# A change to a kernel

A Trainium2 kernel in raw Bass for eight cores. Each change is traced through the code before it is run; then its result is given, and at the end why.

## The inputs

From the reference program:

~~~python
kernel_name = 'mk_lm_tower_d1_tok_ids2048_r4_8c0732'
~~~

The reference program's inputs, by name, type and shape, before any split over the cores:

~~~text
x: int32 [8, 256]
L0_tok_emb: float32 [12500, 75]
L0_tok_W: float32 [75, 512]
L0_tok_b: float32 [512]
L0_attn_Wq: float32 [512, 512]
L0_attn_Wk: float32 [512, 512]
L0_attn_Wv: float32 [512, 512]
L0_attn_Wo: float32 [512, 512]
L0_attn_lambda_q1: float32 [16]
L0_attn_lambda_k1: float32 [16]
L0_attn_lambda_q2: float32 [16]
L0_attn_lambda_k2: float32 [16]
L0_attn_subln_weight: float32 [32]
L0_ffn_w13: float32 [2816, 512]
L0_ffn_w2: float32 [512, 1408]
L0_ffn_norm_w: float32 [1408]
~~~

## The kernel

This version passes the check below. Parts that the changes do not touch are left out, as marked.

~~~python
import numpy as np
import concourse.bass as bass
from concourse import mybir
from concourse.alu_op_type import AluOpType as ALU
from contextlib import ExitStack
F32 = mybir.dt.float32
F32R = mybir.dt.float32r
BF16 = mybir.dt.bfloat16
I32 = mybir.dt.int32
ACT = mybir.ActivationFunctionType
AX = mybir.AxisListType
CORES = 8
T, D, E = 256, 512, 75
H, HD = 16, 16
VD = 2 * HD
F = 1408
P = 128
KD = D // P
KF = F // P
TT = T // P
HC = P // VD
NCH = H // HC
SR = 3 * VD
UNITS = TT * H
PAIRS = UNITS // 2
HH = H // 2
NORM_W = HH * VD
LAMBDA_INIT = 0.8 - 0.6 * float(np.exp(-0.3 * 12))
EPS = 1e-5
ROUND = 1.5 * 2.0 ** 23
CHUNKS = [(0, 512), (512, 512), (1024, 384)]
NC = len(CHUNKS)
HALF_BLOCKS = [range(KD // 2), range(KD // 2, KD)]
WARM_UPS = [9, 10, 3]
KEEP_UPS = 4
BUSY_PAIRS = (0, 7, 8, 10, 13, 14, 15)
SLOTS = 6
IQ_HALVES = [(0, 6), (6, KF)]
W2_PIECES = [(0, 3), (3, 6), (6, 9), (9, KF)]
VAR, RSTD, AMAX, SCALE, INV, MS, RMS, AMAX2, SCALE2, INV2 = range(10)
def schedule():
    jobs = [("WU", 0), ("VT", 0), ("EM", 0), ("EM", 1), ("WU", 1), ("LN", 0), ("LN", 1), ("XT", 0), ("XT", 1)]
    jobs += [("QK", 0), ("LM", 0), ("QK", 1), ("FS", 0), ("FS", 1), ("QK", 2), ("FS", 2), ("FS", 3), ("QK", 3), ("LM", 1)]
    jobs += [("FL", n) for n in range(4)]
    middle = {
        7: [("N1", (0, 0))], 8: [("N2", (0, 0))], 9: [("N3", (0, 0))], 10: [("AC", (0, 0))],
        11: [("NS", (0, 1)), ("N2", (0, 1))], 12: [("N3", (0, 1))], 13: [("AC", (0, 1))],
    }
    end = {
        0: [("V", (0, 0))], 1: [("V", (0, 1)), ("V", (1, 0))], 2: [("V", (1, 1))], 6: [("FS", 4), ("FS", 5), ("FL", 4)],
        7: [("NS", (0, 0))], 8: [("FL", 5), ("FS", 6), ("FS", 7), ("FL", 6), ("FL", 7)], 9: [("AT", (0, 0))],
        10: [("WO", (0, 0)), ("N1", (0, 1)), ("FS", 8), ("FS", 9), ("FL", 8)], 11: [("WO", (0, 1)), ("FL", 9)],
        12: [("AT", (0, 1)), ("FS", 10), ("FS", 11), ("FL", 10), ("FL", 11)], 13: [("WO", (0, 2)), ("WO", (0, 3))],
        15: [("N1", (1, 0)), ("L1", 0)], 16: [("NS", (1, 0)), ("N2", (1, 0)), ("F2", 0), ("L2", 0), ("F3", 0)], 17: [("N3", (1, 0)), ("L3", 0), ("AT", (1, 0))],
    }
    jobs += [("S", 0)]
    for t in range(PAIRS + 3):
        units = [u for u in (2 * t, 2 * t + 1) if u < UNITS]
        mixed = 1 <= t <= PAIRS
        jobs += [("S", u + 1) for u in units if u + 1 < UNITS]
        if units:
            jobs += [("MAX", units[0])]
        if mixed:
            jobs += [("RS", t - 1)]
        if units:
            jobs += [("MAX", units[1])]
        jobs += middle.get(t, [])
        if mixed:
            jobs += [("RT", t - 1), ("MIX", t - 1)]
        jobs += [("EXP", u) for u in units]
        if 2 <= t < PAIRS + 2:
            jobs += [("DT", t - 2)]
        if 3 <= t:
            jobs += [("AV", t - 3)]
        jobs += end.get(t, [])
    jobs += [("AC", (1, 0)), ("N1", (1, 1)), ("NS", (1, 1)), ("QT", 0), ("WO", (1, 0)), ("WO", (1, 1)), ("U1", (0, 0)), ("N2", (1, 1)), ("F2", 1),
             ("N3", (1, 1)), ("AT", (1, 1)), ("AC", (1, 1)), ("F3", 1), ("G1", (0, 0)), ("WO", (1, 2)), ("WO", (1, 3)), ("F2", 2),
             ("U3", (0, 0)), ("U1", (0, 1)), ("L1", 1), ("F3", 2), ("G1", (0, 1)), ("U3", (0, 1)), ("L2", 1), ("G2", (0, 0)), ("G3", (0, 0)), ("U1", (0, 2)), ("L3", 1), ("F2", 3), ("F3", 3),
             ("QT", 1), ("U3", (0, 2)), ("G1", (0, 2)), ("U1", (1, 0)), ("U3", (1, 0)), ("G2", (0, 1)), ("G2", (0, 2)), ("G3", (0, 1)), ("G3", (0, 2)),
             ("GA", (0, 0)), ("GA", (0, 1)), ("G1", (1, 0)), ("U1", (1, 1)), ("U3", (1, 1)), ("GA", (0, 2)), ("I1", 0), ("G1", (1, 1)),
             ("G2", (1, 0)), ("G3", (1, 0)), ("I2", (0, 0)), ("U1", (1, 2)), ("U3", (1, 2)), ("G1", (1, 2)),
             ("G2", (1, 1)), ("G3", (1, 1)), ("GA", (1, 0)), ("I2", (0, 1)), ("IT", (0, 0)), ("G2", (1, 2)), ("G3", (1, 2)), ("GA", (1, 1)),
             ("IT", (0, 1)), ("WU", 2), ("DN", (0, 0)), ("DN", (0, 1)), ("I1", 1),
             ("I2", (1, 0)), ("I2", (1, 1)), ("IT", (1, 0)), ("IT", (1, 1)), ("DN", (1, 0)), ("DN", (1, 1)), ("Y", 0), ("Y", 1)]
    return jobs
SCHEDULE = schedule()
PE_KINDS = ("VT", "EM", "XT", "QK", "V", "S", "DT", "AV", "AT", "WO", "QT", "U1", "U3", "IT", "DN")
FIXED_BANKS = {
    ("VT", 0): 6, ("EM", 0): 7, ("EM", 1): 6, ("XT", 0): 7, ("XT", 1): 6,
    ("V", 0): 6, ("V", 1): 7,
    ("AT", (0, 0)): 6, ("AT", (0, 1)): 6, ("WO", 0): 7, ("QT", 0): 6,
    ("AT", (1, 0)): 6, ("AT", (1, 1)): 3, ("WO", 1): 7, ("QT", 1): 3,
    ("U1", (0, 0)): 0, ("U3", (0, 0)): 1, ("U1", (0, 1)): 2, ("U3", (0, 1)): 6, ("U1", (0, 2)): 0, ("U3", (0, 2)): 1,
# ... lines 94 to 96 left out
BANK_OF_STAGE = {"AC": "AT", "G1": "U1", "G2": "U3", "L1": "WO", "Y": "DN"}
def banks_of(kind, n):
    if kind in BANK_OF_STAGE:
        return [FIXED_BANKS[BANK_OF_STAGE[kind], n]]
    if kind in ("S", "MAX", "EXP"):
        return [n % 3]
    if kind == "QK":
        return [(0, 4), (1, 5), (2, 3), (4, 5)][n]
    if kind == "DT":
        return [3]
    if kind == "AV":
        return [4 + (n // (HH // 2)) % 2]
    if kind in ("V", "WO", "DN"):
        return [FIXED_BANKS[kind, n[0]]]
    return [FIXED_BANKS[kind, n]] if (kind, n) in FIXED_BANKS else []
def half_of_pair(p):
    return divmod(p // (HH // 2), 2)
def need(eng, sem, value):
    if value > 0:
        eng.wait_ge(sem, value)
class Steps:
    def __init__(self, eng, sem):
        self.eng, self.sem, self.done = eng, sem, 0
    def __call__(self, ins):
        self.done += 1
        ins.then_inc(self.sem, 1)
        self.eng.wait_ge(self.sem, self.done)
def overlay(nc, first, then):
    def size(tensors):
        return sum(int(np.prod(shape[1:])) * mybir.dt.size(dt) for _, shape, dt in tensors)
    with ExitStack() as held:
        early = [held.enter_context(nc.sbuf_tensor(*x)) for x in first]
    rest = size(first) - size(then)
    if rest > 0:
        then = then + [(f"after_{then[-1][0]}", [P, rest // mybir.dt.size(F32)], F32)]
    return early, [nc.sbuf_tensor(*x) for x in then]
def build(nc, ids, emb, tok_w, tok_b, wq_t, wk_t, wv_t, wo_t, lams, subln, w13_t, w2_t, norm_w, out):
    scratch = nc.dram_tensor("qk_parts", (NCH, P, 4, T), F32, kind="Internal").ap()
    with ExitStack() as ctx:
        def sb(name, shape, dt=F32):
            return ctx.enter_context(nc.sbuf_tensor(name, shape, dt))
        def laid(first, then):
            early, late = overlay(nc, first, then)
            return early, [ctx.enter_context(x) for x in late]
        def sem(name):
            return ctx.enter_context(nc.semaphore(name))
        (w13_raw,), (w13_lo,) = laid([("w13_raw", [P, KD, 2 * F], F32)], [("w13_lo", [P, KD, 2 * F], F32R)])
        w13_hi = sb("w13_hi", [P, KD, 2 * F], F32R)
        (k_stack, q_stack), (w2_hi, iq, iq_t, inner_1, q_t_1, _) = laid(
            [("k_stack", [P, H, 2 * T], F32R), ("q_stack", [P, H, P], F32R)],
            [("w2_hi", [P, KF, D], F32R), ("iq", [P, F], BF16), ("iq_t", [P, KF, P], F32R), ("inner_1", [P, F], F32), ("q_t_1", [P, KD, P], F32R)])
        with ExitStack() as held:
            wqkv = held.enter_context(nc.sbuf_tensor("wqkv", [P, 3, KD, D], F32))
        with ExitStack() as held:
            w2_raw = held.enter_context(nc.sbuf_tensor("w2_raw", [P, KF, D], F32))
        w2_lo = sb("w2_lo", [P, KF, D], F32R)
        a_t = sb("a_t", [P, KD, P])
        (emb_w, x, vecs, vec_t), (probs, d_t, attn) = laid(
            [("emb_w", [E + 1, D], F32), ("x", [P, TT, D], F32), ("vecs", [P, TT, E], F32), ("vec_t", [E + 1, TT, P], F32)],
            [("probs", [P, SLOTS, 2, T], F32), ("d_t", [P, 2, 2, TT, P], F32), ("attn", [P, H, VD], F32)])
        (x_t, qk_parts), (inv_sum, ssq, rms, col, sum_sq, amax_3, q, relu, gated_0, q_t, _) = laid(
            [("x_t", [P, KD, T], F32), ("qk_parts_sb", [P, 2, 4, T], F32R)],
            [("inv_sum", [P, TT, H], F32), ("ssq", [P, TT, H], F32), ("rms", [P, TT, H], F32), ("ffn_col", [P, TT, 10], F32),
             ("sum_sq", [P, TT, NC], F32), ("amax_3", [P, TT, NC], F32), ("q", [P, D], BF16), ("relu", [P, 512], F32),
             ("gated", [P, F], F32), ("q_t", [P, KD, P], F32R)])
# ... lines 162 to 166 left out
        wo = sb("wo", [P, KD, D])
# ... lines 168 to 170 left out
        ident, ident_b = sb("ident", [P, P]), sb("ident_b", [P, P], BF16)
# ... lines 172 to 177 left out
        lam_in, lam_p = sb("lam_in", [P, 4, HD]), sb("lam_p", [P, 2, HD])
        lam_s, lam_e, neg_lam = sb("lam_s", [P, 2]), sb("lam_e", [P, 2]), sb("neg_lam", [P, 1])
        subln_col = sb("subln_col", [P, 1])
        bank = [ctx.enter_context(nc.psum_tensor(f"bank{n}", [P, 512], F32)) for n in range(8)]
        inner_of = [gated_0[:, :], inner_1[:, :]]
        squares = [bank[4 + half][:, NORM_W:2 * NORM_W].rearrange("p (h e) -> p h e", h=HH) for half in range(2)]
        idx_in, gathered, emb_w_in = sem("idx_in"), [sem("gathered0"), sem("gathered1")], sem("emb_w_in")
        w_in = [sem(f"w_in{n}") for n in range(4)]
        lam_in_ok, norm_in = sem("lam_in_ok"), sem("norm_in")
        w13_in, w2_in = [sem(f"w13_in{n}") for n in range(2 * NC)], [sem(f"w2_in{n}") for n in range(len(W2_PIECES))]
        ident_zero, ident_ok, ident_b_ok, memsets = sem("ident_zero"), sem("ident_ok"), sem("ident_b_ok"), sem("memsets")
        stack_zero = sem("stack_zero")
        lam_sums, lam_exp, lam_ok = sem("lam_sums"), sem("lam_exp"), sem("lam_ok")
        vec_turned, vec_t_ok, emb_done, h_ok = sem("vec_turned"), sem("vec_t_ok"), sem("emb_done"), sem("h_ok")
        var_ok, rstd_ok, x_ok, x_turned, x_t_ok = sem("var_ok"), sem("rstd_ok"), sem("x_ok"), sem("x_turned"), sem("x_t_ok")
        qk_done, qk_hi_ok, qk_lo_ok = sem("qk_done"), sem("qk_hi_ok"), sem("qk_lo_ok")
        qk_stored, stacked = [sem(f"qk_stored{c}") for c in range(NCH)], [[sem(f"stacked{i}{c}") for c in range(NCH)] for i in range(TT)]
        first_q_stacked = sem("first_q_stacked")
        v_done, v_ok = sem("v_done"), sem("v_ok")
        scored, max_ok, exp_ok, mixed_ok = sem("scored"), sem("max_ok"), sem("exp_ok"), sem("mixed_ok")
        rs_ok, rt_ok = sem("rs_ok"), sem("rt_ok")
# ... lines 199 to 209 left out
        def w13_piece(w, n):
            c0, w_ = CHUNKS[n // 2]
            return w[:, :, (n % 2) * F + c0:(n % 2) * F + c0 + w_]
        def w13_part(w, n):
            return w13_piece(w, n // 2)[:, (n % 2) * (KD // 2):(n % 2 + 1) * (KD // 2), :]
        def parts_of(c):
            return scratch[c].rearrange("(h s) x t -> x s h t", h=HC)
        def q_rows(r, c):
            return q_stack[r * VD:(r + 1) * VD, c * HC:(c + 1) * HC, :].bitcast(F32)
        block = ctx.enter_context(nc.Block())
        @block.sync
        def _(sp):
            sp.dma_start(idx[:, :], ids).then_inc(idx_in, 16)
            sp.dma_start(emb_w[0:E, :], tok_w).then_inc(emb_w_in, 16)
            sp.dma_start(emb_w[E:E + 1, :], tok_b).then_inc(emb_w_in, 16)
            for i in range(TT):
                sp.wait_ge(gathered[i], 16)
            for n, src in enumerate((wq_t, wk_t, wv_t)):
                sp.dma_start(wqkv[:, n, :, :], src.rearrange("(k p) e -> p k e", p=P)).then_inc(w_in[n], 16)
            for r in range(P // VD):
                sp.dma_start(subln_col[r * VD:(r + 1) * VD, :], subln).then_inc(lam_in_ok, 16)
            for n, lv in enumerate(lams):
                sp.dma_start(lam_in[:, n, :], lv.partition_broadcast(P)).then_inc(lam_in_ok, 16)
            def load_w13(n):
                sp.dma_start(w13_piece(w13_raw, n), w13_piece(w13_t.rearrange("(k p) f -> p k f", p=P), n)).then_inc(w13_in[n], 16)
            def load_q(i, c):
                for r, part in enumerate((0, 0, 2)):
                    sp.dma_start(q_rows(r, c), parts_of(c)[part][:, :, i * P:(i + 1) * P]).then_inc(stacked[i][c], 16)
            def load_k(c):
                for r, part in enumerate((1, 3, 1)):
                    for a in range(2):
                        rows = slice(r * VD + a * HD, r * VD + (a + 1) * HD)
                        sp.dma_start(k_stack[rows, c * HC:(c + 1) * HC, a * T:(a + 1) * T].bitcast(F32),
                                     parts_of(c)[part, a * HD:(a + 1) * HD]).then_inc(stacked[0][c], 16)
            def load_w2(n):
                k0, k1 = W2_PIECES[n]
                sp.dma_start(w2_raw[:, k0:k1, :], w2_t.rearrange("(k p) d -> p k d", p=P)[:, k0:k1, :]).then_inc(w2_in[n], 16)
            for n in range(2):
                load_w13(n)
            def store_parts(c):
                sp.wait_ge(qk_lo_ok, 2 * (c + 1))
                sp.dma_start(scratch[c], qk_parts[:, c % 2, :, :].bitcast(F32)).then_inc(qk_stored[c], 16)
            store_parts(0)
            sp.wait_ge(stack_zero, 1)
            for c in range(NCH):
                if c + 1 < NCH:
                    store_parts(c + 1)
                sp.wait_ge(qk_stored[c], 16)
                if c > 0:
                    load_q(0, c)
                load_k(c)
            for c in range(NCH):
                sp.wait_ge(scored, (c + 1) * HC)
                load_q(1, c)
                load_w13(2 + c)
                if c == 0:
                    sp.dma_start(wo[:, :, :], wo_t.rearrange("(k p) e -> p k e", p=P)).then_inc(w_in[3], 16)
            sp.dma_start(norm_b[:, :], norm_w.partition_broadcast(P)).then_inc(norm_in, 16)
            sp.wait_ge(qk_done, 2 * NCH)
            sp.wait_ge(v_done, TT)
            for n in range(len(W2_PIECES)):
                load_w2(n)
            for i in range(TT):
                sp.wait_ge(y_ok, i + 1)
                sp.dma_start(out[i * P:(i + 1) * P, :], h[:, i, :]).then_inc(y_stored[i], 16)
            for i in range(TT):
                sp.wait_ge(y_stored[i], 16)
        @block.gpsimd
        def _(pool):
            pool.memset(ident[:, :], 0.0).then_inc(ident_zero, 1)
            pool.wait_ge(ident_zero, 1)
            pool.affine_select(out=ident[:, :], in_=ident[:, :], compare_op=ALU.not_equal, fill=1.0,
                               base=0, pattern=[[-1, P]], channel_multiplier=1).then_inc(ident_ok, 1)
            pool.wait_ge(idx_in, 16)
            for i in range(TT):
                pool.indirect_dma_start(out=vecs[:, i, :], out_offset=None, in_=emb,
                                        in_offset=bass.IndirectOffsetOnAxis(ap=idx[:, i:i + 1], axis=0)).then_inc(gathered[i], 16)
            pool.wait_ge(ident_ok, 1)
            pool.tensor_copy(ident_b[:, :], ident[:, :]).then_inc(ident_b_ok, 1)
            pool.wait_ge(memsets, 1)
            def rsqrt(dst, src, n, ready, level, done):
                pool.wait_ge(ready, level)
                pool.tensor_tensor(dst, src, minus_half[:, 0:n], ALU.pow).then_inc(done, 1)
            for kind, n in SCHEDULE:
                if kind == "LN":
                    rsqrt(rstd[:, n:n + 1], var_eps[:, n:n + 1], 1, var_ok, n + 1, rstd_ok)
                elif kind == "N2":
                    i, half = n
                    heads = slice(half * HH, (half + 1) * HH)
                    rsqrt(rms[:, i, heads], ssq[:, i, heads], HH, ssq_ok, 2 * i + half + 1, rms_ok)
                elif kind == "L1":
                    rsqrt(col[:, n, RSTD:RSTD + 1], col[:, n, VAR:VAR + 1], 1, var2_ok, n + 1, rstd2_ok)
                elif kind == "I1":
                    rsqrt(col[:, n, RMS:RMS + 1], col[:, n, MS:MS + 1], 1, ms_ok, n + 1, rms2_ok)
                elif kind == "QK" and n == 0:
                    pool.wait_ge(qk_stored[0], 16)
                    for r, part in enumerate((0, 0, 2)):
                        pool.dma_start(q_rows(r, 0), parts_of(0)[part][:, :, 0:P]).then_inc(first_q_stacked, 16)
                elif kind == "FL":
                    pool.wait_ge(w13_hi_ok[n % 2], n // 2 + 1)
                    pool.tensor_tensor(w13_part(w13_lo, n), w13_part(w13_raw, n), w13_part(w13_hi, n).bitcast(F32),
                                       ALU.subtract).then_inc(w13_lo_ok, 1)
                elif kind == "F3":
                    k0, k1 = W2_PIECES[n]
                    pool.wait_ge(w2_hi_ok[n % 2], n // 2 + 1)
                    pool.tensor_tensor(w2_lo[:, k0:k1, :], w2_raw[:, k0:k1, :], w2_hi[:, k0:k1, :].bitcast(F32),
                                       ALU.subtract).then_inc(w2_lo_ok, 1)
                elif kind == "G3" and n[0] == 0:
                    c0, w = CHUNKS[n[1]]
                    if n[1] == 0:
                        pool.wait_ge(norm_in, 16)
                    pool.wait_ge(sums_ok, n[1] + 1)
                    pool.tensor_tensor(gated_0[:, c0:c0 + w], gated_0[:, c0:c0 + w], norm_b[:, c0:c0 + w], ALU.mult).then_inc(inner_ok, 1)
                elif kind == "G3" and n[1] < NC - 1:
                    c0, w = CHUNKS[n[1]]
                    pool.wait_ge(gated_ok, NC + n[1] + 1)
                    pool.tensor_tensor(inner_1[:, c0:c0 + w], gated_of[1][:, c0:c0 + w], norm_b[:, c0:c0 + w], ALU.mult).then_inc(inner_ok, 1)
        @block.scalar
        def _(act):
            activation = nc.scalar.activation
            for kind, n in SCHEDULE:
                b = [bank[k] for k in banks_of(kind, n)]
                if kind == "VT":
                    act.wait_ge(vec_turned, 1)
                    act.wait_ge(memsets, 2)
                    activation(vec_t[0:E, :, :], b[0][0:E, 0:T].rearrange("p (i t) -> p i t", i=TT), ACT.Copy).then_inc(vec_t_ok, 1)
                elif kind == "EM":
                    act.wait_ge(emb_done, n + 1)
                    activation(h[:, n, :], b[0][:, :], ACT.Copy, scale=float(np.sqrt(np.float32(D)))).then_inc(h_ok, 1)
                elif kind == "XT":
                    act.wait_ge(x_turned, n + 1)
                    activation(x_t[:, :, n * P:(n + 1) * P], b[0][:, :].rearrange("p (k t) -> p k t", k=KD), ACT.Copy).then_inc(x_t_ok, 1)
                elif kind == "QK":
                    act.wait_ge(qk_done, 2 * n + 1)
                    if n >= 2:
                        act.wait_ge(qk_stored[n - 2], 16)
                    activation(qk_parts[:, n % 2, 0, :], b[0][:, 0:T], ACT.Copy, scale=HD ** -0.5).then_inc(qk_hi_ok, 1)
                    act.wait_ge(qk_done, 2 * n + 2)
                    activation(qk_parts[:, n % 2, 1, :], b[1][:, 0:T], ACT.Copy).then_inc(qk_hi_ok, 1)
                elif kind == "V" and n[1] == 1:
                    act.wait_ge(v_done, n[0] + 1)
                    activation(v[:, n[0], :], b[0][:, :], ACT.Copy).then_inc(v_ok, 1)
                elif kind == "LM" and n == 1:
                    act.wait_ge(lam_sums, 1)
                    activation(lam_e[:, :], lam_s[:, :], ACT.Exp).then_inc(lam_exp, 1)
                elif kind == "EXP":
                    act.wait_ge(max_ok, n + 1)
                    if n == 0:
                        act.wait_ge(x_turned, TT)
                    need(act, d_turned, (n - SLOTS) // 2 + 1)
                    for a in range(2):
                        activation(probs[:, n % SLOTS, a, :], b[0][:, a * T:(a + 1) * T], ACT.Exp, bias=neg_max[:, n, a:a + 1],
                                   accum_out=sums[:, n, a:a + 1]).then_inc(exp_ok, 1)
                elif kind == "DT":
                    act.wait_ge(d_turned, n + 1)
                    need(act, av_done, n - 1)
                    activation(d_t[:, n % 2, :, :, :], b[0][:, :].rearrange("p (u j t) -> p u j t", u=2, j=TT), ACT.Copy).then_inc(d_t_ok, 1)
                elif kind == "NS":
                    i, half = n
# ... lines 369 to 395 left out
                elif kind == "G3":
                    i, c = n
                    c0, w = CHUNKS[c]
                    act.wait_ge(gated_ok, NC * i + c + 1)
                    activation(relu_of[(NC * i + c) % 2][:, 0:w], gated_of[i][:, c0:c0 + w], ACT.Square,
                               accum_out=sum_sq[:, i, c:c + 1]).then_inc(sums_ok, 1)
                elif kind == "I2":
                    i, half = n
# ... lines 404 to 406 left out
                    if n == (0, 0):
                        act.wait_ge(scored, UNITS)
                    activation(iq[:, k0 * P:k1 * P], inner_of[i][:, k0 * P:k1 * P], ACT.Copy, bias=-ROUND).then_inc(iq_ok, 1)
                elif kind == "IT":
                    i, half = n
# ... lines 412 to 414 left out
                    activation(iq_t[:, k0:k1, :], b[0][:, :].bitcast(BF16)[:, 0:(k1 - k0) * P].rearrange("p (k t) -> p k t", t=P),
                               ACT.Copy).then_inc(iq_t_ok, 1)
                elif kind == "FS" and n % 2 == 0:
                    act.wait_ge(w13_in[n // 2], 16)
                    activation(w13_part(w13_hi, n), w13_part(w13_raw, n), ACT.Copy).then_inc(w13_hi_ok[0], 1)
                elif kind == "F2" and n % 2 == 0:
                    k0, k1 = W2_PIECES[n]
                    act.wait_ge(w2_in[n], 16)
                    act.wait_ge(scored, H + k1)
                    activation(w2_hi[:, k0:k1, :], w2_raw[:, k0:k1, :], ACT.Copy).then_inc(w2_hi_ok[0], 1)
        @block.vector
        def _(dve):
            vec = nc.vector
            step = Steps(dve, dve_step)
            vec.memset(minus_half[:, :], -0.5).then_inc(memsets, 1)
            vec.memset(vec_t[:, :, :], 1.0).then_inc(memsets, 1)
            vec.memset(k_stack[:, :, :].bitcast(F32), 0.0).then_inc(stack_zero, 1)
            def c_(i, k):
                return col[:, i, k:k + 1]
            def mean_variance(i):
                step(vec.bn_stats(stats[:, i, :], h[:, i, :]))
                step(vec.bn_aggr(mv[:, i, :], stats[:, i, :]))
            for kind, n in SCHEDULE:
                b = [bank[k] for k in banks_of(kind, n)]
                if kind == "LN":
                    dve.wait_ge(h_ok, n + 1)
                    mean_variance(n)
                    vec.tensor_scalar(var_eps[:, n:n + 1], mv[:, n, 1:2], EPS, None, ALU.add).then_inc(var_ok, 1)
                    dve.wait_ge(rstd_ok, n + 1)
                    vec.tensor_scalar(x[:, n, :], h[:, n, :], mv[:, n, 0:1], rstd[:, n:n + 1], ALU.subtract, ALU.mult).then_inc(x_ok, 1)
                elif kind == "QK":
                    dve.wait_ge(qk_hi_ok, 2 * n + 1)
                    vec.scalar_tensor_tensor(out=qk_parts[:, n % 2, 2, :], in0=b[0][:, 0:T], scalar=HD ** -0.5,
                                             in1=qk_parts[:, n % 2, 0, :].bitcast(F32), op0=ALU.mult, op1=ALU.subtract).then_inc(qk_lo_ok, 1)
                    dve.wait_ge(qk_hi_ok, 2 * n + 2)
                    vec.tensor_tensor(qk_parts[:, n % 2, 3, :], b[1][:, 0:T], qk_parts[:, n % 2, 1, :].bitcast(F32),
                                      ALU.subtract).then_inc(qk_lo_ok, 1)
                elif kind == "LM" and n == 0:
                    dve.wait_ge(lam_in_ok, 16 * (len(lams) + P // VD))
                    step(vec.tensor_tensor(lam_p[:, :, :], lam_in[:, 0:4:2, :], lam_in[:, 1:4:2, :], ALU.mult))
                    vec.tensor_reduce(lam_s[:, :], lam_p[:, :, :], AX.X, ALU.add).then_inc(lam_sums, 1)
                    vec.tensor_scalar(subln_col[:, :], subln_col[:, :], 1.0 - LAMBDA_INIT, None, ALU.mult).then_inc(lam_ok, 1)
                elif kind == "LM":
                    dve.wait_ge(lam_exp, 1)
                    step(vec.tensor_tensor(neg_lam[:, :], lam_e[:, 1:2], lam_e[:, 0:1], ALU.subtract))
                    step(vec.tensor_scalar(neg_lam[:, :], neg_lam[:, :], -LAMBDA_INIT, None, ALU.add))
                elif kind == "MAX":
                    dve.wait_ge(scored, n + 1)
                    vec.tensor_reduce(neg_max[:, n, :], b[0][:, :].rearrange("p (a t) -> p a t", a=2), AX.X, ALU.max,
                                      negate=True).then_inc(max_ok, 1)
                elif kind == "RS":
                    dve.wait_ge(exp_ok, 4 * (n + 1))
                    us = slice(2 * n, 2 * n + 2)
                    vec.reciprocal(ratio[:, us], sums[:, us, 1]).then_inc(rs_ok, 1)
                elif kind == "RT":
                    dve.wait_ge(rs_ok, n + 1)
                    us = slice(2 * n, 2 * n + 2)
                    vec.scalar_tensor_tensor(out=ratio[:, us], in0=sums[:, us, 0], scalar=neg_lam[:, 0:1], in1=ratio[:, us],
                                             op0=ALU.mult, op1=ALU.mult).then_inc(rt_ok, 1)
                elif kind == "MIX":
                    dve.wait_ge(rt_ok, n + 1)
# ... lines 476 to 535 left out
                elif kind == "I1":
                    dve.wait_ge(sums_ok, NC * (n + 1))
                    step(vec.tensor_reduce(c_(n, MS), sum_sq[:, n, :], AX.X, ALU.add))
                    vec.tensor_scalar(c_(n, MS), c_(n, MS), 1.0 / F, EPS, ALU.mult, ALU.add).then_inc(ms_ok, 1)
                    step(vec.tensor_reduce(c_(n, AMAX2), amax_3[:, n, :], AX.X, ALU.max))
                    dve.wait_ge(rms2_ok, n + 1)
                    step(vec.tensor_scalar(c_(n, AMAX2), c_(n, AMAX2), c_(n, RMS), 1e-5, ALU.mult, ALU.max))
                    step(vec.reciprocal(c_(n, SCALE2), c_(n, AMAX2)))
                    vec.tensor_scalar(c_(n, INV2), c_(n, AMAX2), 1.0 / 127.0, None, ALU.mult)
                    step(vec.tensor_scalar(c_(n, SCALE2), c_(n, SCALE2), 127.0, c_(n, RMS), ALU.mult, ALU.mult))
                elif kind == "I2":
# ... lines 547 to 549 left out
                    step(vec.tensor_scalar(part, part, c_(i, SCALE2), 127.0, ALU.mult, ALU.min))
                    vec.tensor_scalar(part, part, -128.0, ROUND, ALU.max, ALU.add).then_inc(biased2_ok, 1)
                elif kind == "FS" and n % 2 == 1:
                    dve.wait_ge(w13_in[n // 2], 16)
                    vec.tensor_copy(w13_part(w13_hi, n), w13_part(w13_raw, n)).then_inc(w13_hi_ok[1], 1)
                elif kind == "F2" and n % 2 == 1:
                    k0, k1 = W2_PIECES[n]
                    dve.wait_ge(w2_in[n], 16)
                    dve.wait_ge(scored, H + k1)
                    vec.tensor_copy(w2_hi[:, k0:k1, :], w2_raw[:, k0:k1, :]).then_inc(w2_hi_ok[1], 1)
                elif kind == "Y":
                    dve.wait_ge(down_done, n + 1)
                    vec.scalar_tensor_tensor(out=h[:, n, :], in0=b[0][:, :], scalar=c_(n, INV2), in1=h[:, n, :],
                                             op0=ALU.mult, op1=ALU.add).then_inc(y_ok, 1)
        @block.tensor
        def _(pe):
            matmul, transpose = nc.tensor.matmul, nc.tensor.transpose
            def freed(kind, n):
                return {"VT": lambda: (vec_t_ok, 1), "EM": lambda: (h_ok, n + 1), "XT": lambda: (x_t_ok, n + 1),
                        "QK": lambda: (qk_lo_ok, 2 * (n + 1)), "V": lambda: (v_ok, n[0] + 1), "S": lambda: (exp_ok, 2 * (n + 1)),
                        "DT": lambda: (d_t_ok, n + 1), "AV": lambda: (ssq_ok, n // (HH // 2) + 1),
                        "AT": lambda: (a_t_ok, 2 * n[0] + n[1] + 1), "WO": lambda: (var2_ok, n[0] + 1), "QT": lambda: (q_t_ok, n + 1),
                        "U1": lambda: (relu_ok, NC * n[0] + n[1] + 1),
                        "U3": lambda: (gated_ok, NC * n[0] + n[1] + 1), "IT": lambda: (iq_t_ok, 2 * n[0] + n[1] + 1),
                        "DN": lambda: (y_ok, n[0] + 1)}[kind]()
            holder = {}
            for kind, n in SCHEDULE:
# ... lines 577 to 579 left out
                for k in banks_of(kind, n):
                    held = holder.get(k)
                    same_sum = held and kind == held[0] and (kind == "AV" and half_of_pair(n) == half_of_pair(held[1])
                                                             or kind in ("V", "WO", "DN") and n[0] == held[1][0])
                    if held and not same_sum:
                        pe.wait_ge(*freed(*held))
                    holder[k] = (kind, n)
                if kind == "WU":
                    if 0 in holder:
                        pe.wait_ge(*freed(*holder[0]))
                    pe.wait_ge(ident_ok, 1)
                    for _ in range(WARM_UPS[n]):
                        matmul(bank[0][:, 0:P], ident[:, :], ident[:, :], start=True, stop=True)
                elif kind == "VT":
                    pe.wait_ge(ident_ok, 1)
                    for i in range(TT):
                        pe.wait_ge(gathered[i], 16)
                        last = transpose(b[0][0:E, i * P:(i + 1) * P], vecs[:, i, :], ident[:, :])
                    last.then_inc(vec_turned, 1)
                elif kind == "EM":
                    pe.wait_ge(vec_t_ok, 1)
                    pe.wait_ge(emb_w_in, 32)
                    matmul(b[0][:, :], vec_t[:, n, :], emb_w[:, :], start=True, stop=True).then_inc(emb_done, 1)
                elif kind == "XT":
                    pe.wait_ge(x_ok, n + 1)
                    for k in range(KD):
                        last = transpose(b[0][:, k * P:(k + 1) * P], x[:, n, k * P:(k + 1) * P], ident[:, :])
                    last.then_inc(x_turned, 1)
                elif kind == "QK":
                    pe.wait_ge(x_t_ok, TT)
                    for a in range(2):
                        pe.wait_ge(w_in[a], 16)
                        for k in range(KD):
                            last = matmul(b[a][:, 0:T], wqkv[:, a, k, n * P:(n + 1) * P], x_t[:, k, :],
                                          start=(k == 0), stop=(k == KD - 1))
                        last.then_inc(qk_done, 1)
                elif kind == "V":
                    pe.wait_ge(w_in[2], 16)
                    i, half = n
                    for k in HALF_BLOCKS[half]:
                        last = matmul(b[0][:, :], x_t[:, k, i * P:(i + 1) * P], wqkv[:, 2, k, :], start=(k == 0), stop=(k == KD - 1))
                    if half == 1:
                        last.then_inc(v_done, 1)
                elif kind == "S":
                    i, hd = divmod(n, H)
                    if hd % HC == 0:
                        pe.wait_ge(stacked[i][hd // HC], 16 * (6 if n == 0 else 9 if i == 0 else 3))
                        if n == 0:
                            pe.wait_ge(first_q_stacked, 16 * 3)
                    matmul(b[0][:, :], q_stack[0:SR, hd, :], k_stack[0:SR, hd, :], start=True, stop=True).then_inc(scored, 1)
                elif kind == "DT":
                    for s in range(2):
                        u = 2 * n + s
                        pe.wait_ge(mixed_ok, u + 1)
                        for j in range(TT):
                            last = transpose(b[0][:, (s * TT + j) * P:(s * TT + j + 1) * P], probs[:, u % SLOTS, 0, j * P:(j + 1) * P], ident[:, :])
                    last.then_inc(d_turned, 1)
                elif kind == "AV":
                    pe.wait_ge(d_t_ok, n + 1)
                    pe.wait_ge(v_ok, TT)
                    pe.wait_ge(w13_hi_ok[0], 1)
                    for _ in range(KEEP_UPS if n not in BUSY_PAIRS else 0):
                        matmul(b[0][:, NORM_W:2 * NORM_W], w13_hi[:, 0, 0:P], w13_hi[:, 0, 0:NORM_W], start=True, stop=True)
# ... lines 643 to 649 left out
                elif kind == "AT":
                    i, half = n
                    pe.wait_ge(attn_ok, 2 * i + half + 1)
                    flat = attn[:, :, :].rearrange("p h e -> p (h e)")
                    for k in range(2):
# ... lines 655 to 699 left out
def kernel(**inputs):
# ... lines 701 to 715 left out
    d = {k: nc.dram_tensor(k, v.shape, mybir.dt.from_np(v.dtype), kind="ExternalInput").ap() for k, v in of_core[0].items()}
    out = nc.dram_tensor("h_out", (T, D), F32, kind="ExternalOutput").ap()
# ... lines 718 to 722 left out
~~~

## The check

Each version is built for the chip and then run in the instruction-level simulator with its race detector on. The run must end, and the outputs must be finite and agree with the reference within bounds. A version can fail by a data race, a semaphore race, a deadlock, NaN or inf, wrong values, a read of memory that it has not written, or a refusal by the build. The simulator fills memory that was never written with NaN and refuses most reads of bytes that still belong to an earlier tile. The race detector takes semaphore waits and drains, with what follows from them, as order. Queue order serves between TensorE's matmuls and transposes, except in the row-tile case below; on another engine it does not order a compute instruction's write after an earlier compute instruction's read, whatever the distance. It also counts as data races, when nothing orders them, two engines on one PSUM bank and 32-partition quadrant, reads included; two matmuls from different row tiles of one tiling mode into one bank and quadrant; and two Pool instructions in which different Q7 cores both read or both write the same 16 partitions, the cores being counted from each operand's start partition. A wait on an engine's compute instruction covers its earlier compute instructions. Most reads of SBUF or PSUM bytes last written under another tensor's name are refused, padding included.

## Change 1, to the kernel above

~~~diff
--- before.py
+++ after.py
@@ -40,14 +40,13 @@
 VAR, RSTD, AMAX, SCALE, INV, MS, RMS, AMAX2, SCALE2, INV2 = range(10)
 def schedule():
     jobs = [("WU", 0), ("VT", 0), ("EM", 0), ("EM", 1), ("WU", 1), ("LN", 0), ("LN", 1), ("XT", 0), ("XT", 1)]
-    jobs += [("QK", 0), ("LM", 0), ("QK", 1), ("FS", 0), ("FS", 1), ("QK", 2), ("FS", 2), ("FS", 3), ("QK", 3), ("LM", 1)]
-    jobs += [("FL", n) for n in range(4)]
+    jobs += [("QK", 0), ("LM", 0), ("QK", 1), ("LM", 1)]
     middle = {
         7: [("N1", (0, 0))], 8: [("N2", (0, 0))], 9: [("N3", (0, 0))], 10: [("AC", (0, 0))],
         11: [("NS", (0, 1)), ("N2", (0, 1))], 12: [("N3", (0, 1))], 13: [("AC", (0, 1))],
     }
     end = {
-        0: [("V", (0, 0))], 1: [("V", (0, 1)), ("V", (1, 0))], 2: [("V", (1, 1))], 6: [("FS", 4), ("FS", 5), ("FL", 4)],
+        0: [("V", (0, 0)), ("V", (0, 1))], 1: [("QK", 2), ("V", (1, 0))], 2: [("V", (1, 1)), ("FS", 0), ("FS", 1)], 3: [("QK", 3)], 4: [("FS", 2), ("FS", 3), ("FL", 0), ("FL", 1)], 5: [("FL", 2), ("FL", 3)], 6: [("FS", 4), ("FS", 5), ("FL", 4)],
         7: [("NS", (0, 0))], 8: [("FL", 5), ("FS", 6), ("FS", 7), ("FL", 6), ("FL", 7)], 9: [("AT", (0, 0))],
         10: [("WO", (0, 0)), ("N1", (0, 1)), ("FS", 8), ("FS", 9), ("FL", 8)], 11: [("WO", (0, 1)), ("FL", 9)],
         12: [("AT", (0, 1)), ("FS", 10), ("FS", 11), ("FL", 10), ("FL", 11)], 13: [("WO", (0, 2)), ("WO", (0, 3))],
@@ -87,7 +86,7 @@
 PE_KINDS = ("VT", "EM", "XT", "QK", "V", "S", "DT", "AV", "AT", "WO", "QT", "U1", "U3", "IT", "DN")
 FIXED_BANKS = {
     ("VT", 0): 6, ("EM", 0): 7, ("EM", 1): 6, ("XT", 0): 7, ("XT", 1): 6,
-    ("V", 0): 6, ("V", 1): 7,
+    ("V", 0): 3, ("V", 1): 6,
     ("AT", (0, 0)): 6, ("AT", (0, 1)): 6, ("WO", 0): 7, ("QT", 0): 6,
     ("AT", (1, 0)): 6, ("AT", (1, 1)): 3, ("WO", 1): 7, ("QT", 1): 3,
     ("U1", (0, 0)): 0, ("U3", (0, 0)): 1, ("U1", (0, 1)): 2, ("U3", (0, 1)): 6, ("U1", (0, 2)): 0, ("U3", (0, 2)): 1,
@@ -101,7 +100,7 @@
     if kind in ("S", "MAX", "EXP"):
         return [n % 3]
     if kind == "QK":
-        return [(0, 4), (1, 5), (2, 3), (4, 5)][n]
+        return [(4, 5), (6, 7), (4, 5), (7, 5)][n]
     if kind == "DT":
         return [3]
     if kind == "AV":
@@ -131,7 +130,6 @@
         then = then + [(f"after_{then[-1][0]}", [P, rest // mybir.dt.size(F32)], F32)]
     return early, [nc.sbuf_tensor(*x) for x in then]
 def build(nc, ids, emb, tok_w, tok_b, wq_t, wk_t, wv_t, wo_t, lams, subln, w13_t, w2_t, norm_w, out):
-    scratch = nc.dram_tensor("qk_parts", (NCH, P, 4, T), F32, kind="Internal").ap()
     with ExitStack() as ctx:
         def sb(name, shape, dt=F32):
             return ctx.enter_context(nc.sbuf_tensor(name, shape, dt))
@@ -142,8 +140,8 @@
             return ctx.enter_context(nc.semaphore(name))
         (w13_raw,), (w13_lo,) = laid([("w13_raw", [P, KD, 2 * F], F32)], [("w13_lo", [P, KD, 2 * F], F32R)])
         w13_hi = sb("w13_hi", [P, KD, 2 * F], F32R)
-        (k_stack, q_stack), (w2_hi, iq, iq_t, inner_1, q_t_1, _) = laid(
-            [("k_stack", [P, H, 2 * T], F32R), ("q_stack", [P, H, P], F32R)],
+        (k_split, q_all), (w2_hi, iq, iq_t, inner_1, q_t_1) = laid(
+            [("k_split", [P, NCH, 2, T], F32), ("q_all", [P, NCH, T], F32)],
             [("w2_hi", [P, KF, D], F32R), ("iq", [P, F], BF16), ("iq_t", [P, KF, P], F32R), ("inner_1", [P, F], F32), ("q_t_1", [P, KD, P], F32R)])
         with ExitStack() as held:
             wqkv = held.enter_context(nc.sbuf_tensor("wqkv", [P, 3, KD, D], F32))
@@ -154,8 +152,8 @@
         (emb_w, x, vecs, vec_t), (probs, d_t, attn) = laid(
             [("emb_w", [E + 1, D], F32), ("x", [P, TT, D], F32), ("vecs", [P, TT, E], F32), ("vec_t", [E + 1, TT, P], F32)],
             [("probs", [P, SLOTS, 2, T], F32), ("d_t", [P, 2, 2, TT, P], F32), ("attn", [P, H, VD], F32)])
-        (x_t, qk_parts), (inv_sum, ssq, rms, col, sum_sq, amax_3, q, relu, gated_0, q_t, _) = laid(
-            [("x_t", [P, KD, T], F32), ("qk_parts_sb", [P, 2, 4, T], F32R)],
+        (x_t,), (inv_sum, ssq, rms, col, sum_sq, amax_3, q, relu, gated_0, q_t) = laid(
+            [("x_t", [P, KD, T], F32)],
             [("inv_sum", [P, TT, H], F32), ("ssq", [P, TT, H], F32), ("rms", [P, TT, H], F32), ("ffn_col", [P, TT, 10], F32),
              ("sum_sq", [P, TT, NC], F32), ("amax_3", [P, TT, NC], F32), ("q", [P, D], BF16), ("relu", [P, 512], F32),
              ("gated", [P, F], F32), ("q_t", [P, KD, P], F32R)])
@@ -178,6 +176,7 @@
         lam_in, lam_p = sb("lam_in", [P, 4, HD]), sb("lam_p", [P, 2, HD])
         lam_s, lam_e, neg_lam = sb("lam_s", [P, 2]), sb("lam_e", [P, 2]), sb("neg_lam", [P, 1])
         subln_col = sb("subln_col", [P, 1])
+        half_mask = sb("half_mask", [P, 2])
         bank = [ctx.enter_context(nc.psum_tensor(f"bank{n}", [P, 512], F32)) for n in range(8)]
         inner_of = [gated_0[:, :], inner_1[:, :]]
         squares = [bank[4 + half][:, NORM_W:2 * NORM_W].rearrange("p (h e) -> p h e", h=HH) for half in range(2)]
@@ -186,13 +185,11 @@
         lam_in_ok, norm_in = sem("lam_in_ok"), sem("norm_in")
         w13_in, w2_in = [sem(f"w13_in{n}") for n in range(2 * NC)], [sem(f"w2_in{n}") for n in range(len(W2_PIECES))]
         ident_zero, ident_ok, ident_b_ok, memsets = sem("ident_zero"), sem("ident_ok"), sem("ident_b_ok"), sem("memsets")
-        stack_zero = sem("stack_zero")
+        masked = sem("masked")
         lam_sums, lam_exp, lam_ok = sem("lam_sums"), sem("lam_exp"), sem("lam_ok")
         vec_turned, vec_t_ok, emb_done, h_ok = sem("vec_turned"), sem("vec_t_ok"), sem("emb_done"), sem("h_ok")
         var_ok, rstd_ok, x_ok, x_turned, x_t_ok = sem("var_ok"), sem("rstd_ok"), sem("x_ok"), sem("x_turned"), sem("x_t_ok")
-        qk_done, qk_hi_ok, qk_lo_ok = sem("qk_done"), sem("qk_hi_ok"), sem("qk_lo_ok")
-        qk_stored, stacked = [sem(f"qk_stored{c}") for c in range(NCH)], [[sem(f"stacked{i}{c}") for c in range(NCH)] for i in range(TT)]
-        first_q_stacked = sem("first_q_stacked")
+        qk_done, q_all_ok, k_split_ok = sem("qk_done"), sem("q_all_ok"), sem("k_split_ok")
         v_done, v_ok = sem("v_done"), sem("v_ok")
         scored, max_ok, exp_ok, mixed_ok = sem("scored"), sem("max_ok"), sem("exp_ok"), sem("mixed_ok")
         rs_ok, rt_ok = sem("rs_ok"), sem("rt_ok")
@@ -212,10 +209,6 @@
             return w[:, :, (n % 2) * F + c0:(n % 2) * F + c0 + w_]
         def w13_part(w, n):
             return w13_piece(w, n // 2)[:, (n % 2) * (KD // 2):(n % 2 + 1) * (KD // 2), :]
-        def parts_of(c):
-            return scratch[c].rearrange("(h s) x t -> x s h t", h=HC)
-        def q_rows(r, c):
-            return q_stack[r * VD:(r + 1) * VD, c * HC:(c + 1) * HC, :].bitcast(F32)
         block = ctx.enter_context(nc.Block())
         @block.sync
         def _(sp):
@@ -232,38 +225,14 @@
                 sp.dma_start(lam_in[:, n, :], lv.partition_broadcast(P)).then_inc(lam_in_ok, 16)
             def load_w13(n):
                 sp.dma_start(w13_piece(w13_raw, n), w13_piece(w13_t.rearrange("(k p) f -> p k f", p=P), n)).then_inc(w13_in[n], 16)
-            def load_q(i, c):
-                for r, part in enumerate((0, 0, 2)):
-                    sp.dma_start(q_rows(r, c), parts_of(c)[part][:, :, i * P:(i + 1) * P]).then_inc(stacked[i][c], 16)
-            def load_k(c):
-                for r, part in enumerate((1, 3, 1)):
-                    for a in range(2):
-                        rows = slice(r * VD + a * HD, r * VD + (a + 1) * HD)
-                        sp.dma_start(k_stack[rows, c * HC:(c + 1) * HC, a * T:(a + 1) * T].bitcast(F32),
-                                     parts_of(c)[part, a * HD:(a + 1) * HD]).then_inc(stacked[0][c], 16)
             def load_w2(n):
                 k0, k1 = W2_PIECES[n]
                 sp.dma_start(w2_raw[:, k0:k1, :], w2_t.rearrange("(k p) d -> p k d", p=P)[:, k0:k1, :]).then_inc(w2_in[n], 16)
             for n in range(2):
                 load_w13(n)
-            def store_parts(c):
-                sp.wait_ge(qk_lo_ok, 2 * (c + 1))
-                sp.dma_start(scratch[c], qk_parts[:, c % 2, :, :].bitcast(F32)).then_inc(qk_stored[c], 16)
-            store_parts(0)
-            sp.wait_ge(stack_zero, 1)
-            for c in range(NCH):
-                if c + 1 < NCH:
-                    store_parts(c + 1)
-                sp.wait_ge(qk_stored[c], 16)
-                if c > 0:
-                    load_q(0, c)
-                load_k(c)
-            for c in range(NCH):
-                sp.wait_ge(scored, (c + 1) * HC)
-                load_q(1, c)
-                load_w13(2 + c)
-                if c == 0:
-                    sp.dma_start(wo[:, :, :], wo_t.rearrange("(k p) e -> p k e", p=P)).then_inc(w_in[3], 16)
+            sp.dma_start(wo[:, :, :], wo_t.rearrange("(k p) e -> p k e", p=P)).then_inc(w_in[3], 16)
+            for n in range(2, 2 * NC):
+                load_w13(n)
             sp.dma_start(norm_b[:, :], norm_w.partition_broadcast(P)).then_inc(norm_in, 16)
             sp.wait_ge(qk_done, 2 * NCH)
             sp.wait_ge(v_done, TT)
@@ -301,10 +270,6 @@
                     rsqrt(col[:, n, RSTD:RSTD + 1], col[:, n, VAR:VAR + 1], 1, var2_ok, n + 1, rstd2_ok)
                 elif kind == "I1":
                     rsqrt(col[:, n, RMS:RMS + 1], col[:, n, MS:MS + 1], 1, ms_ok, n + 1, rms2_ok)
-                elif kind == "QK" and n == 0:
-                    pool.wait_ge(qk_stored[0], 16)
-                    for r, part in enumerate((0, 0, 2)):
-                        pool.dma_start(q_rows(r, 0), parts_of(0)[part][:, :, 0:P]).then_inc(first_q_stacked, 16)
                 elif kind == "FL":
                     pool.wait_ge(w13_hi_ok[n % 2], n // 2 + 1)
                     pool.tensor_tensor(w13_part(w13_lo, n), w13_part(w13_raw, n), w13_part(w13_hi, n).bitcast(F32),
@@ -341,11 +306,7 @@
                     activation(x_t[:, :, n * P:(n + 1) * P], b[0][:, :].rearrange("p (k t) -> p k t", k=KD), ACT.Copy).then_inc(x_t_ok, 1)
                 elif kind == "QK":
                     act.wait_ge(qk_done, 2 * n + 1)
-                    if n >= 2:
-                        act.wait_ge(qk_stored[n - 2], 16)
-                    activation(qk_parts[:, n % 2, 0, :], b[0][:, 0:T], ACT.Copy, scale=HD ** -0.5).then_inc(qk_hi_ok, 1)
-                    act.wait_ge(qk_done, 2 * n + 2)
-                    activation(qk_parts[:, n % 2, 1, :], b[1][:, 0:T], ACT.Copy).then_inc(qk_hi_ok, 1)
+                    activation(q_all[:, n, :], b[0][:, 0:T], ACT.Copy, scale=HD ** -0.5).then_inc(q_all_ok, 1)
                 elif kind == "V" and n[1] == 1:
                     act.wait_ge(v_done, n[0] + 1)
                     activation(v[:, n[0], :], b[0][:, :], ACT.Copy).then_inc(v_ok, 1)
@@ -420,7 +381,7 @@
                 elif kind == "F2" and n % 2 == 0:
                     k0, k1 = W2_PIECES[n]
                     act.wait_ge(w2_in[n], 16)
-                    act.wait_ge(scored, H + k1)
+                    act.wait_ge(scored, UNITS)
                     activation(w2_hi[:, k0:k1, :], w2_raw[:, k0:k1, :], ACT.Copy).then_inc(w2_hi_ok[0], 1)
         @block.vector
         def _(dve):
@@ -428,7 +389,8 @@
             step = Steps(dve, dve_step)
             vec.memset(minus_half[:, :], -0.5).then_inc(memsets, 1)
             vec.memset(vec_t[:, :, :], 1.0).then_inc(memsets, 1)
-            vec.memset(k_stack[:, :, :].bitcast(F32), 0.0).then_inc(stack_zero, 1)
+            dve.wait_ge(ident_ok, 1)
+            vec.tensor_reduce(half_mask[:, :], ident[:, :].rearrange("p (b a s) -> p a b s", b=P // VD, a=2), AX.XY, ALU.add).then_inc(masked, 1)
             def c_(i, k):
                 return col[:, i, k:k + 1]
             def mean_variance(i):
@@ -443,12 +405,10 @@
                     dve.wait_ge(rstd_ok, n + 1)
                     vec.tensor_scalar(x[:, n, :], h[:, n, :], mv[:, n, 0:1], rstd[:, n:n + 1], ALU.subtract, ALU.mult).then_inc(x_ok, 1)
                 elif kind == "QK":
-                    dve.wait_ge(qk_hi_ok, 2 * n + 1)
-                    vec.scalar_tensor_tensor(out=qk_parts[:, n % 2, 2, :], in0=b[0][:, 0:T], scalar=HD ** -0.5,
-                                             in1=qk_parts[:, n % 2, 0, :].bitcast(F32), op0=ALU.mult, op1=ALU.subtract).then_inc(qk_lo_ok, 1)
-                    dve.wait_ge(qk_hi_ok, 2 * n + 2)
-                    vec.tensor_tensor(qk_parts[:, n % 2, 3, :], b[1][:, 0:T], qk_parts[:, n % 2, 1, :].bitcast(F32),
-                                      ALU.subtract).then_inc(qk_lo_ok, 1)
+                    dve.wait_ge(masked, 1)
+                    dve.wait_ge(qk_done, 2 * n + 2)
+                    for a in range(2):
+                        vec.tensor_scalar(k_split[:, n, a, :], b[1][:, 0:T], half_mask[:, a:a + 1], None, ALU.mult).then_inc(k_split_ok, 1)
                 elif kind == "LM" and n == 0:
                     dve.wait_ge(lam_in_ok, 16 * (len(lams) + P // VD))
                     step(vec.tensor_tensor(lam_p[:, :, :], lam_in[:, 0:4:2, :], lam_in[:, 1:4:2, :], ALU.mult))
@@ -555,7 +515,7 @@
                 elif kind == "F2" and n % 2 == 1:
                     k0, k1 = W2_PIECES[n]
                     dve.wait_ge(w2_in[n], 16)
-                    dve.wait_ge(scored, H + k1)
+                    dve.wait_ge(scored, UNITS)
                     vec.tensor_copy(w2_hi[:, k0:k1, :], w2_raw[:, k0:k1, :]).then_inc(w2_hi_ok[1], 1)
                 elif kind == "Y":
                     dve.wait_ge(down_done, n + 1)
@@ -566,7 +526,7 @@
             matmul, transpose = nc.tensor.matmul, nc.tensor.transpose
             def freed(kind, n):
                 return {"VT": lambda: (vec_t_ok, 1), "EM": lambda: (h_ok, n + 1), "XT": lambda: (x_t_ok, n + 1),
-                        "QK": lambda: (qk_lo_ok, 2 * (n + 1)), "V": lambda: (v_ok, n[0] + 1), "S": lambda: (exp_ok, 2 * (n + 1)),
+                        "QK": lambda: (k_split_ok, 2 * (n + 1)), "V": lambda: (v_ok, n[0] + 1), "S": lambda: (exp_ok, 2 * (n + 1)),
                         "DT": lambda: (d_t_ok, n + 1), "AV": lambda: (ssq_ok, n // (HH // 2) + 1),
                         "AT": lambda: (a_t_ok, 2 * n[0] + n[1] + 1), "WO": lambda: (var2_ok, n[0] + 1), "QT": lambda: (q_t_ok, n + 1),
                         "U1": lambda: (relu_ok, NC * n[0] + n[1] + 1),
@@ -583,6 +543,8 @@
                                                              or kind in ("V", "WO", "DN") and n[0] == held[1][0])
                     if held and not same_sum:
                         pe.wait_ge(*freed(*held))
+                        if held[0] == "QK":
+                            pe.wait_ge(q_all_ok, held[1] + 1)
                     holder[k] = (kind, n)
                 if kind == "WU":
                     if 0 in holder:
@@ -622,11 +584,11 @@
                         last.then_inc(v_done, 1)
                 elif kind == "S":
                     i, hd = divmod(n, H)
-                    if hd % HC == 0:
-                        pe.wait_ge(stacked[i][hd // HC], 16 * (6 if n == 0 else 9 if i == 0 else 3))
-                        if n == 0:
-                            pe.wait_ge(first_q_stacked, 16 * 3)
-                    matmul(b[0][:, :], q_stack[0:SR, hd, :], k_stack[0:SR, hd, :], start=True, stop=True).then_inc(scored, 1)
+                    c, rows = hd // HC, slice(hd % HC * VD, (hd % HC + 1) * VD)
+                    pe.wait_ge(q_all_ok, c + 1)
+                    pe.wait_ge(k_split_ok, 2 * (c + 1))
+                    matmul(b[0][:, :], q_all[rows, c, i * P:(i + 1) * P], k_split[rows, c, :, :].rearrange("p a t -> p (a t)"),
+                           start=True, stop=True).then_inc(scored, 1)
                 elif kind == "DT":
                     for s in range(2):
                         u = 2 * n + s
~~~

### Trace

**Step 1. Hunks in order.**
- `schedule()`: QK 2/3 and FS/FL 0–3 move into the `end` table. V (0,1) moves to t=0.
- `FIXED_BANKS` and `banks_of`: V is on 3 and 6, QK on (4,5), (6,7), (4,5), (7,5).
- `scratch`, the stacks, `qk_parts` and their DMAs go. `k_split` and `q_all` come in, and both `laid` lists lose a filler name.
- `half_mask` and the semaphores `masked`, `q_all_ok`, `k_split_ok` are new.
- SP issues wo and all w13 loads without `scored` waits. The Pool q loads go.
- ACT writes `q_all`. DVE builds the mask and writes `k_split`. Both F2 branches wait for `scored` at UNITS.
- PE: new `freed` for QK, an additional `q_all_ok` wait, and S with 32 contraction rows.

**Step 2. Do the overlays unpack and fit?** `k_split` is 4·2·256·4 = 8192 bytes and `q_all` 4096, so 12288 in all. The later list is 22528+2816+5632+5632+2048 = 38656. `rest` is negative, no filler is appended, and five names meet five tensors. For `x_t` the early size is 4096 and the later one 128·3+80+24+24+1024+2048+5632+2048 = 11264. Again there is no filler, and ten names meet ten tensors. The later tensors extend past the early ones, but everything after them is allocated after they are held. The old totals were 40960 and 12288, so space shrinks; `half_mask` adds 8 bytes.

**Step 3. Is the mask right?** `ident` viewed as `(b a s)` with b=4, a=2 gives s=16. `AX.XY` sums b and s, so `half_mask[p,a]` is 1 exactly when (p//16)%2 equals a. The output is [128,2] against a view [128,2,4,16]. DVE waits for `ident_ok`, which Pool raises before anything that needs DVE, so no cycle forms. The pointer-scalar read is guarded by `dve.wait_ge(masked, 1)`. The Trainium skill's "VectorE: DVE Perf Modes" warns that the `DRAIN` after every DVE op does not make a same-engine read-after-write safe; here the semaphore does.

**Step 4. Does S compute the same scores?** Output partition p of QK c is head 4c+p//32, component p%32. For hd=5: c=1, rows 32:64. `q_all` holds scaled q for those rows. `k_split[...,0,:]` keeps the first 16 rows of each head and `[...,1,:]` the last 16. The product over 32 rows is q1·k1 in columns 0–255 and q2·k2 in columns 256–511, as MAX and EXP expect. For unit 31: i=1, hd=15, c=3, rows 96:128, query columns 128:256. Operands are now both plain F32, 512 columns fill one bank, and `(a t)` is contiguous. Precision is no worse than the split product.

**Step 5. Are starts 32 and 96 legal, and do row tiles collide?** The Trainium skill's "TensorE: Matmul & The Clock Gate" gives 0/32/64/96 as tile positions and measures four row tiles with K=32, N=512. PE order does not protect two row tiles of one tiling mode in one bank and quadrant. Units n and n+3 share bank n%3 and have different rows: S 0 is on rows 0:32 and S 3 on rows 96:128, both in bank 0. Before S 3, `freed("S", 0)` waits `exp_ok >= 2`, and those EXPs follow MAX 0 and hence `scored >= 1`. The middle pair, S 13 and S 16 in bank 1, waits for 28; the last, S 28 and S 31, waits for 58. Adjacent units use different banks. WU 1 writes bank 0 without a holder; S 0 waits `k_split_ok >= 2`, which follows QK 0 and so covers the earlier warm-ups.

**Step 6. Bank handover for QK and V.**
- QK 0 takes fresh 4 and 5.
- QK 1 takes 6 and 7 after `x_t_ok`.
- V 0 takes fresh bank 3 at t=0.
- QK 2 at t=1 holds for `k_split_ok >= 2` and `q_all_ok >= 1`.
- V 1 takes bank 6 after levels 4 and 2. Its second half at t=2 is the same sum, and nothing enters bank 6 between.
- DT 0 takes bank 3 after `v_ok >= 1`.
- AV 0 takes bank 4 after levels 6 and 3.
- QK 3 at t=3 takes 7 and 5 after QK 1 and QK 2.
- AV 4 takes 5 after 8 and 4.

Within one QK, ACT reads only `b[0]` and DVE only `b[1]`, in different banks. ACT may read `b[0]` while PE fills `b[1]`; those are different banks as well.

**Step 7. Does a queue cycle arise?** PE at t=0: S 1, S 2, V (0,0), V (0,1). ACT: EXP 0, EXP 1, then V on `v_done >= 1`. At t=1 S 3 needs EXP 0, already ahead of V on ACT. QK 2 on DVE comes after MIX 0, which needs earlier S only. S 8 is issued at t=3 and needs `q_all_ok >= 3`, `k_split_ok >= 6`: QK 2 stands at the end of t=1 in all three queues. S 12 is issued at t=5 and needs QK 3 from t=3. AV 0 needs `v_ok >= 2` and `w13_hi_ok[0] >= 1`; V (1,1) and FS 0 stand at the end of t=2, before AV 0 at t=3. LM 0/1 keep their order. The queues advance.

**Step 8. Early w13 loads.** All six pieces are disjoint, each with its own `w13_in[n]`. `w13_lo` shares the addresses of `w13_raw`, so could a late load overwrite a residual? FL n waits `w13_hi_ok`, raised after the wait on its own piece's load, and touches only that piece. FS remains in order 0 to 11, so `n // 2 + 1` still counts rightly. No other tensor shares `w13_raw`, and wo is separate.

**Step 9. Reuse of old bytes.** `w2_hi` rows 0–5 lie on `k_split` and `q_all`. Unit 31 still reads chunk 3, so a partial threshold would be too early; the code has `wait_ge(scored, UNITS)` on both engines. S also waited for both writers, which orders ACT's overwrite of DVE bytes and the reverse. S 31 is issued at t=15 and F2 starts at t=16, so that wait is reachable. `w2_raw` waits for `qk_done >= 8` and `v_done >= 2`. `x_t` is now read by QK 3 at t=3; the first of its late occupants are written in partly left-out N1 and N2 code, scheduled from t=7. Those deciding waits are not printed, but the AV work they consume sits behind QK 3 on PE.

**Step 10. Removed waits.** With `stacked`, `first_q_stacked` and `qk_stored` go the DMAs and the `qk_parts` writes they guarded. S has direct waits on both new writers, and each chunk of `q_all` and `k_split` is written once in full, under its own name, before its read.

**Step 11. Forecast.** No fault was met. The riskiest new access is S in four row tiles over three shared banks; the `exp_ok` wait in `freed` closes it. Remaining doubt is a builder limit on an operand starting at partition 96 and the unprinted first writes over `x_t`. The version should pass.

Verdict before the run: it passes the check (chance of passing: 85 in 100).

### Result

The version passed the check. It also gave the right result on a Trainium2 chip.

## Why change 1 passed

A near version deadlocked:

~~~text
DeadlockException: Deadlock detected!
simulate(): machine quiescent with 47 timeline(s) still parked — deadlock:
  core 0 I-1037: parked on SemWait { wait: SyncWait { sync_type: semaphore, id: 178, ant_name: Some("w13_hi_ok0"), wait_mode: sem_ge_imm, wait_value: Some(1), wait_reg: None }, receive_overhead_ns: 29 }
  core 0 I-110: parked on SemWait { wait: SyncWait { sync_type: semaphore, id: 178, ant_name: Some("w13_hi_ok0"), wait_mode: sem_ge_imm, wait_value: Some(1), wait_reg: None }, receive_overhead_ns: 35 }
[cut]
~~~

From that version to this one:

~~~diff
--- before.py
+++ after.py
@@ -47,5 +47,5 @@
     }
     end = {
-        0: [("V", (0, 0)), ("V", (0, 1))], 1: [("QK", 2), ("V", (1, 0))], 2: [("V", (1, 1))], 3: [("QK", 3), ("FS", 0), ("FS", 1)], 4: [("FS", 2), ("FS", 3), ("FL", 0), ("FL", 1)], 5: [("FL", 2), ("FL", 3)], 6: [("FS", 4), ("FS", 5), ("FL", 4)],
+        0: [("V", (0, 0)), ("V", (0, 1))], 1: [("QK", 2), ("V", (1, 0))], 2: [("V", (1, 1)), ("FS", 0), ("FS", 1)], 3: [("QK", 3)], 4: [("FS", 2), ("FS", 3), ("FL", 0), ("FL", 1)], 5: [("FL", 2), ("FL", 3)], 6: [("FS", 4), ("FS", 5), ("FL", 4)],
         7: [("NS", (0, 0))], 8: [("FL", 5), ("FS", 6), ("FS", 7), ("FL", 6), ("FL", 7)], 9: [("AT", (0, 0))],
         10: [("WO", (0, 0)), ("N1", (0, 1)), ("FS", 8), ("FS", 9), ("FL", 8)], 11: [("WO", (0, 1)), ("FL", 9)],
~~~

The weak place is the position of `("FS", 0)`. PE's AV 0 executes `pe.wait_ge(w13_hi_ok[0], 1)`, and the count first comes from FS 0 on ACT. Each trip of the loop appends `("AV", t - 3)` before `end.get(t, [])`, so AV 0 stands at t=3 ahead of everything in entry 3.

The passing line puts FS 0 in entry 2, behind `("V", (1, 1))`. ACT's wait there, `v_done >= 2`, is met by PE work issued before AV 0. FS 0's only wait is for its own load.

The near version put FS 0 in entry 3, behind `("QK", 3)`. PE then stops at AV 0 for `w13_hi_ok[0] >= 1`. ACT stops earlier in its own queue, at QK 3's `act.wait_ge(qk_done, 2 * n + 1)`, level 7. PE raises that level only in QK 3, after AV 0. The two engines wait on each other.

The message shows I-1037 and I-110 parked on `w13_hi_ok0` at 1. They are likely PE's AV 0 and Pool's FL 0, which waits for the same level; it names no engine, and the ACT side is not in the printed part. The deciding rule, in-order waits on each queue, comes from the code and fits the message.

The trace in hindsight. The forecast was right. Step 7 decided it: "V (1,1) and FS 0 stand at the end of t=2, before AV 0 at t=3". It did not add that QK 3 ahead of FS 0 on ACT would close a cycle.

One clause of step 9 is false as worded: "the AV work they consume sits behind QK 3 on PE". AV 0 stands before QK 3 at t=3; only AV 1 to AV 3 of that half stand behind it.

Step 9 rested on left-out lines for the first writes over `x_t`. The pass shows that the checker found no race there and accepted S operands at partition 96. The chip run gave the right result with those operands; it does not prove the hidden waits.

To carry over. When jobs move in a schedule shared by in-order engine queues, find each unconditional wait on a moved job's semaphore, then check every wait ahead of the producer on its own queue for work that the waiting engine issues later.
